# A change to a kernel

A Trainium2 kernel in Tile for eight cores. Each change is traced through the code before it is run; then its result is given, and at the end why.

## The inputs

From the reference program:

~~~python
kernel_name = 'mk_decoder_postln_d1_seqx_r4_b1d858'
~~~

The reference program's inputs, by name, type and shape, before any split over the cores:

~~~text
x: bfloat16 [4, 512, 512]
ctx_1024: bfloat16 [4, 512, 256]
L0_attn_W_in: bfloat16 [512, 2048]
L0_attn_conv_kernel: bfloat16 [1024, 1, 4]
L0_attn_conv_bias: bfloat16 [1024]
L0_attn_W_x: bfloat16 [1024, 160]
L0_attn_W_dt: bfloat16 [128, 1024]
L0_attn_b_dt: bfloat16 [1024]
L0_attn_W_out: bfloat16 [1024, 512]
L0_attn_A_log: bfloat16 [1024, 16]
L0_attn_D: bfloat16 [1024]
L0_xattn_Wq: bfloat16 [128, 256]
L0_xattn_bq: bfloat16 [128]
L0_xattn_Wk: bfloat16 [128, 256]
L0_xattn_bk: bfloat16 [128]
L0_ffn_weight: bfloat16 [512, 512]
L0_ffn_bias: bfloat16 [512]
~~~

## The kernel

This version passes the check below. Parts that the changes do not touch are left out, as marked.

~~~python
import numpy as np
from concourse import mybir
import concourse.bass as bass
from concourse.replica_groups import CoreAddress, logical_to_physical_core_id, get_dma_mask_from_physical
A = mybir.AluOpType
F = mybir.ActivationFunctionType
AX = mybir.AxisListType
POOL = mybir.EngineType.Pool
BF = mybir.dt.bfloat16
F32 = mybir.dt.float32
F16 = mybir.dt.float16
MAGIC = 12582912.0
# ... lines 13 to 31 left out
    to = logical_to_physical_core_id(base + target_rank, arm.node_id_4)
# ... lines 33 to 48 left out
class Plan:
    HOP = 0.15
    PEN = {"V": 8.0, "G": 2.0}
    def __init__(self, caps):
        self.ops, self.wr, self.rd, self.caps = [], {}, {}, caps
    def add(self, eng, cost, fn, r=(), w=(), due=0.0, lat=0.0, at=0.0, after=()):
        o = Op()
        o.engs = eng if isinstance(eng, dict) else {eng: cost}
        o.fn, o.due, o.lat, o.at = fn, due, lat, at
        o.bufs = [b for b in {id(b): b for b in (*r, *w) if isinstance(b, Buf)}.values()]
        deps = {id(d): d for d in after}
        for t in r:
            k = id(t) if isinstance(t, Buf) else t
            if k in self.wr:
                deps[id(self.wr[k])] = self.wr[k]
            self.rd.setdefault(k, []).append(o)
        for t in w:
            k = id(t) if isinstance(t, Buf) else t
            for d in self.rd.get(k, []) + ([self.wr[k]] if k in self.wr else []):
                if d is not o:
                    deps[id(d)] = d
            self.wr[k], self.rd[k] = o, []
        o.deps = list(deps.values())
        for b in o.bufs:
            b.users += 1
        o.end = None
        self.ops.append(o)
        return o
    def run(self):
# ... lines 78 to 82 left out
        while pend:
# ... lines 84 to 90 left out
            while progress:
                progress = False
                for e in free:
# ... lines 94 to 119 left out
                    o.end = o.fin + o.lat
# ... lines 121 to 132 left out
            if not cand:
                raise RuntimeError("plan is stuck %r" % [(o.fn.__code__.co_firstlineno, o.due, [b.tag for b in o.bufs if not b.held], [d.fn.__code__.co_firstlineno for d in o.deps if d.end is None]) for o in pend[:40]])
            now = min(cand)
        for o in order:
# ... lines 137 to 139 left out
            o.fn(o.eng)
        return order
def kernel(tc, ins, outs):
    nc = tc.nc
    V, S, G, T, SP = nc.vector, nc.scalar, nc.gpsimd, nc.tensor, nc.sync
    x, ctx = ins["x"], ins["ctx_1024"]
    NJ = 4
    ET = mybir.EngineType
    EN = {"V": V, "G": G}
    with tc.sbuf_pool(name="cst", bufs=1) as cp, tc.sbuf_pool(name="wrk", bufs=2) as wp, \
            tc.psum_pool(name="ps", bufs=1) as pp, tc.tile_pool(name="dr", bufs=1, space=bass.MemoryType.DRAM) as dp, \
            tc.manual_schedule(engines={ET.PE, ET.DVE, ET.Activation, ET.Pool}):
        caps = dict(d1=3, gen=2, yp=1, op=1, E=4, b=3, t1=2, so=3, qe=2, qo=2, p_=2, yz=2, mt=2, wf=1, pe=1, pn=1,
                    wT=1, wqz=1, atT=1, fA=1, fC=1, bA=1, bB=2, zs=2, zq=1, o3=1)
        P = Plan(caps)
        def PS(tag, shape=(128, 512), dt=F32):
            return Buf(tag, lambda: pp.tile(list(shape), dt, name=tag, tag=tag, bufs=caps[tag]))
        def SB(tag, shape, dt=BF):
            return Buf(tag, lambda: wp.tile(list(shape), dt, name=tag, tag=tag, bufs=caps[tag]))
        x_rows = cp.tile([128, 4, 512], BF, name="x_rows", tag="sxr")
        w_ih = cp.tile([128, 4, 512], BF, name="w_ih", tag="swin")
# ... lines 161 to 167 stand in the diff
        ck = cp.tile([128, 4, 4], BF, name="ck")
# ... lines 169 to 174 stand in the diff
        SP.dma_start(out=w_dt[:], in_=ins["L0_attn_W_dt"][:, :])
        bdt = cp.tile([1, 512], BF, name="bdt")
        SP.dma_start(out=bdt[:], in_=ins["L0_attn_b_dt"].rearrange("(o e) -> o e", o=1))
        alog = cp.tile([128, 4, 16], BF, name="alog")
        SP.dma_start(out=alog[:], in_=ins["L0_attn_A_log"].rearrange("(p j) n -> p j n", j=4))
        SP.dma_start(out=x_rows[:, 2:4, :], in_=X[:, 2:4, :])
        SP.dma_start(out=w_ig[:], in_=W[:, :, 1, bass.ds(half * 512, 512)])
        dvec = cp.tile([128, 4], BF, name="dvec")
        SP.dma_start(out=dvec[:], in_=ins["L0_attn_D"].rearrange("(p j) -> p j", j=4))
        w_out = cp.tile([128, 4, 512], BF, name="w_out")
        SP.dma_start(out=w_out[:], in_=ins["L0_attn_W_out"].rearrange("(p j) h -> p j h", j=4))
        fw = cp.tile([128, 4, 512], BF, name="fw")
        c_sb = cp.tile([128, 4, 256], BF, name="c_sb")
# ... lines 188 to 190 left out
        def late_loads(e):
            SP.dma_start(out=c_sb[:], in_=ctx[0].rearrange("(a p) c -> p a c", p=128))
            SP.dma_start(out=wq[:, 0, :], in_=ins["L0_xattn_Wq"][:, :])
            SP.dma_start(out=wq[:, 1, :], in_=ins["L0_xattn_Wk"][:, :])
            SP.dma_start(out=bqk[:, 0:1], in_=ins["L0_xattn_bq"].rearrange("(p o) -> p o", o=1))
            SP.dma_start(out=bqk[:, 1:2], in_=ins["L0_xattn_bk"].rearrange("(p o) -> p o", o=1))
            SP.dma_start(out=fw[:], in_=ins["L0_ffn_weight"].rearrange("(a p) d -> p a d", p=128))
            SP.dma_start(out=fb[:], in_=ins["L0_ffn_bias"][:].partition_broadcast(128))
        for t, tm in dict(x0=3.0, w_ih=5.3, ck=3.4, cb=3.4, w_x=6.0, w_dt=6.5, alog=6.7, x1=7.5, w_ig=9.0, w_out=10.5).items():
            P.add("DMA_" + t, 0.01, lambda e: None, w=[t], at=tm)
        idn = cp.tile([128, 128], BF, name="idn")
        G.memset(idn[:], 0.0)
        G.affine_select(out=idn[:], in_=idn[:], compare_op=A.not_equal, fill=1.0, base=0,
                        pattern=[[-1, 128]], channel_multiplier=1)
        idh = cp.tile([128, 128], BF, name="idh")
        G.tensor_scalar(idh[:], idn[:], 0.5, 0.0, A.mult, A.add)
        idf = cp.tile([128, 128], F16, name="idf")
        G.tensor_scalar(idf[:], idn[:], 1.0, 0.0, A.mult, A.add)
        onb = cp.tile([128, 128], BF, name="onb")
        V.memset(onb[:], 1.0)
        junk_w = cp.tile([128, 128], BF, name="junk_w")
        V.memset(junk_w[:], 0.0)
        eps = cp.tile([128, 1], F32, name="eps")
        V.memset(eps[:], EPS)
        ones = cp.tile([1, 256], BF, name="ones")
        V.memset(ones[:], 1.0)
        hid = cp.tile([128, 4, 516], BF, name="hid", tag="shid")
        V.memset(hid[:, :, 0:3], 0.0)
# ... lines 219 to 223 left out
        S.preload_act_table_set("silu_and_others")
        hA = S.partition_id() % 2
        gat = [nc.dram_tensor("gat0", [128, 8, 512], BF), cp.tile([128, 8, 512], BF, name="gat1")]
        pdt = [cp.tile([128, 256], BF, name=f"pdt{t}") for t in range(2)]
        rdt = [cp.tile([128, 256], BF, name=f"rdt{t}") for t in range(2)]
        pbc = [cp.tile([32, 256], BF, name=f"pbc{t}") for t in range(2)]
# ... lines 230 to 233 left out
        rcv = [t[:] for t in rdt + rbc + ryo + gat]
        xT = [cp.tile([128, 2, 2, 256], BF, name=f"xT{t}") for t in range(2)]
        diag = cp.tile([128, 4, 5, 128], BF, name="diag")
        cbf = cp.tile([128, 4], F32, name="cbf")
        hs = [cp.tile([128, 4, 2, 128], BF, name=f"hs{t}") for t in range(2)]
        Wh = w_ih[:].rearrange("p k (e j) -> p k j e", j=4)
# ... lines 240 to 247 left out
        Be = [cp.tile([128, 16, 128], BF, name=f"Be{t}") for t in range(2)]
        Cb = [cp.tile([128, 2, 16, 128], BF, name=f"Cb{t}") for t in range(2)]
        dB = [[cp.tile([128, 4, 128], BF, name=f"dB{t}_{q}") for q in range(4)] for t in range(2)]
        wu = [cp.tile([128, 4, 128], BF, name=f"wu{t}") for t in range(2)]
        bcs = [cp.tile([32, 256], BF, name=f"bcs{t}") for t in range(2)]
        bc_d = [dp.tile([2, 16, 128], BF, name=f"bc_d{t}") for t in range(2)]
        bb_d = [dp.tile([16, 128], BF, name=f"bb_d{t}") for t in range(2)]
        bcT = [cp.tile([128, 64], F32, name=f"bcT{t}") for t in range(2)]
        gT = [cp.tile([128, 128], BF, name=f"gT{t}") for t in range(2)]
        gb = [cp.tile([128, 128], BF, name=f"gb{t}") for t in range(2)]
        carry = [cp.tile([128, 16], BF, name=f"carry{j}") for j in range(NJ)]
        tmp0 = [cp.tile([128, 16], BF, name=f"tmp{j}") for j in range(NJ)]
        wT = Buf("wT", lambda: cp.tile([128, 4, 512], BF, name="wT", tag="sxr"))
        wqz = Buf("wqz", lambda: cp.tile([128, 4, 512], BF, name="wqz", tag="swin"))
        ctxT = [cp.tile([128, 512], BF, name=f"ctxT{c}") for c in range(2)]
        wqT = [cp.tile([128, 2, 128], BF, name=f"wqT{c}") for c in range(2)]
# ... lines 264 to 270 stand in the diff
                    pt = PS("gen", (128, 1024), BF)
                    def tr(e, kk=kk, pt=pt):
                        ptv = pt[:, 0:512].rearrange("p (k c) -> p k c", k=2)
                        for k in range(2):
                            for a in range(2):
                                T.transpose(ptv[:, k, a * 128:a * 128 + 128],
                                            x_rows[:, th * 2 + a, (kk * 2 + k) * 128:(kk * 2 + k) * 128 + 128], idn[:])
                    def ev(e, kk=kk, pt=pt):
                        ptv = pt[:, 0:512].rearrange("p (k c) -> p k c", k=2)
                        if e == "V":
                            V.tensor_copy(xT[th][:, kk], ptv)
                        else:
                            S.activation(xT[th][:, kk], ptv, F.Copy)
# ... lines 284 to 295 stand in the diff
            def hidden(th, j, due):
                t0 = th * 256
                hp = PS("d1" if not th else "gen")
# ... lines 299 to 305 stand in the diff
                def mm(e):
                    for k in range(4):
                        T.matmul(dst()[:, off:off + 256], diag[:, j, k, :], hid[:, j, t0 + k:t0 + k + 256], start=(k == 0), stop=(k == 3))
                return mm
            def silu(th, j, src, off):
                return lambda e: S.activation(hs[th][:, j].rearrange("p a k -> p k a"),
                                              src()[:, off:off + 256].rearrange("p (k a) -> p k a", a=2), F.Silu, bias=cbf[:, j:j + 1])
            def send_x(th, due):
                def fn(e):
                    for arm in tc.SwitchCoreId([POOL], n=128):
                        kw, m = route(arm, (arm.logical % 8) ^ 1)
# ... lines 317 to 354 stand in the diff
                        T.transpose(tp[:, a * 32:a * 32 + 32], bcs[th][:, a * 128:a * 128 + 128], idn[0:32, 0:32])
                P.add("PE", 0.15, tr, r=[f"bcs{th}"], w=[tp], due=due + 0.2)
                P.add("V", 0.13, lambda e: V.tensor_copy(bcT[th][:], tp[:, 0:64]), r=[tp], w=[f"bcT{th}"], due=due + 0.3)
                for q in range(4):
                    def mk(e, q=q):
                        EN[e].tensor_tensor(dB[th][q][:], idn[:].unsqueeze(1).to_broadcast([128, 4, 128]),
                                            bcT[th][:, 32 + q * 4:36 + q * 4].unsqueeze(2).to_broadcast([128, 4, 128]), A.mult)
                    P.add({"V": 0.6, "G": 0.99} if not th else {"G": 0.99, "V": 0.6}, 0, mk, r=[f"bcT{th}"], w=[f"dB{th}{q}"], due=due + 1 + q * 2)
                pr = cp.tile([128, 16], F32, name=f"pr{th}")
                gs = cp.tile([128, 1], F32, name=f"gs{th}")
                def gm(e):
                    V.tensor_tensor(pr[:], bcT[th][:, 0:16], bcT[th][:, 16:32], A.mult)
                    V.tensor_reduce(gs[:], pr[:], AX.X, A.add)
                    V.tensor_scalar(gT[th][:], idn[:], gs[:, 0:1], None, A.mult)
                P.add("V", 0.6, gm, r=[f"bcT{th}"], w=[f"gT{th}"], due=due + 7)
                gp = PS("gen")
                P.add("PE", 0.11, lambda e: T.matmul(gp[:, 0:128], onb[:], gT[th][:], start=True, stop=True), r=[f"gT{th}"], w=[gp], due=due + 7.5)
                P.add("V", 0.2, lambda e: V.tensor_copy(gb[th][:], gp[:, 0:128]), r=[gp], w=[f"gb{th}"], due=due + 8)
                P.add({"G": 1.11, "V": 0.34}, 0,
                      lambda e: EN[e].tensor_tensor(wu[th][:], u[th][:, :, 0, :], gb[th][:].unsqueeze(1).to_broadcast([128, 4, 128]), A.mult),
                      r=[f"gb{th}"] + [f"u{th}{j}" for j in range(NJ)], w=[f"wu{th}"], due=due + 9)
            def softplus(th, j0, n, due):
# ... lines 377 to 390 stand in the diff
                    S.activation(mt[:, 0:c], mt[:, 0:c], F.Exp, scale=-1.0)
                    S.activation(mt[:, 0:c], mt[:, 0:c], F.Ln, bias=1.0)
                P.add("A", 0.6 + 0.65 * n, ae, r=[dps, "lnexp"], w=[mt], due=due + 0.5)
                dc = dcat[th]
                def fin(e):
                    V.scalar_tensor_tensor(dc[:, js, 0:2, :], dps[:, 0:c].rearrange("p (j a k) -> p j a k", a=2, k=128), 0.0,
                                           mt[:, 0:c].rearrange("p (j a k) -> p j a k", a=2, k=128), A.max, A.add)
                P.add("V", 0.07 + 0.27 * n, fin, r=[dps, mt], w=[f"de{th}{j}" for j in range(j0, j0 + n)], due=due + 1)
                def fin2(e):
                    E_ = EN[e]
                    E_.tensor_tensor(dc[:, js, 2, :], dc[:, js, 0, :], dc[:, js, 1, :], A.add)
# ... lines 402 to 414 stand in the diff
                def tr(e):
                    for jj in range(n):
                        T.transpose(tp[:, jj * 128:jj * 128 + 128], u[th][:, j0 + jj, 1, :], idn[:])
# ... lines 418 to 430 stand in the diff
                hidden(1, j, 13.0 + j)
                P.add("PE", 0.5, conv(1, j, 0, (lambda j=j: cv1.t[:, j // 2, :]), (j % 2) * 256), r=[f"diag{j}", f"hid{j}0", f"hid{j}1"] + ([cv1] if j else []),
                      w=[cv1], due=13.5 + j)
            E, B_, SO, DS, Q, Y, Z, OP = {}, {}, {}, {}, {}, {}, {}, {}
            ex_last = {}
            E2P = (5, 7, 9, 11, 13)
            def thj(g):
                return g // 8, g // 2 % 4, g % 2
            def unit_a(g, after=()):
                th, j, h = thj(g)
                hs_ = slice(h * 8, h * 8 + 8)
                d = D(g)
                E[g] = SB("E", (128, 3, 8, 128))
                e2 = g in E2P
                for n in range(8):
                    o = P.add("A", 0.374 if e2 else 0.507, lambda e, n=n: S.activation(
                        E[g][:, 0:2, n, :] if e2 else E[g][:, :, n, :], dcat[th][:, j, 0:2] if e2 else dcat[th][:, j], F.Exp,
                        scale=aneg[:, j, h * 8 + n:h * 8 + n + 1]),
                              r=[f"d{th}{j}", f"de{th}{j}", "aneg", "lnexp"] + ([E[g]] if n else []), w=[E[g]] if n == 0 else [], due=d + n * 0.1, after=after)
                    ex_last.setdefault(g, []).append(o)
                if e2:
                    def ep(e):
                        G.tensor_tensor(E[g][:, 2, :, 1:128], E[g][:, 0, :, 1:128], E[g][:, 1, :, 1:128], A.mult)
                        G.memset(E[g][:, 2, :, 0:1], 0.0)
                    P.add("G", 2.2, ep, r=[E[g]], w=[f"E2{g}"], due=d + 3.5, after=ex_last[g])
# ... lines 456 to 462 stand in the diff
                    P.add("V", 0.09, lambda e: V.tensor_tensor(tmp0[j][:], a20[:, j, :], carry[j][:], A.mult),
                          r=["a20", f"carry{j}0", f"carry{j}1"], w=[f"tmp{j}"], due=d + 3)
                SO[g] = SB("so", (128, 8, 128))
                DS[g] = [PS("d1") for _ in range(2)]
                for q in range(2):
                    cs = slice(h * 8 + q * 4, h * 8 + q * 4 + 4)
                    P.add("PE", 0.43, lambda e, q=q, cs=cs: T.matmul(DS[g][q][:], uT[th][:, j, :], dB[th][h * 2 + q][:], start=True, stop=False),
                          r=[f"uT{th}{j}", f"dB{th}{h * 2 + q}"], w=[DS[g][q]], due=d + 3.5)
                for q in range(2):
                    cs = slice(h * 8 + q * 4, h * 8 + q * 4 + 4)
                    def dm(e, q=q, cs=cs):
                        if th:
                            T.matmul(DS[g][q][:].rearrange("p (n k) -> p n k", k=128)[:, :, 0], idn[:], tmp0[j][:, cs], start=False, stop=False)
                        T.matmul(DS[g][q][:], idn[:], t1[:, q * 4:q * 4 + 4], start=False, stop=True)
                    P.add("PE", 0.45, dm, r=[t1, DS[g][q]] + ([f"tmp{j}"] if th else []), w=[DS[g][q]], due=d + 4.1)
                    def sc(e, q=q):
                        V.tensor_tensor_scan(SO[g][:, q * 4:q * 4 + 4].rearrange("p n k -> p (n k)"),
                                             E[g][:, 2, q * 4:q * 4 + 4].rearrange("p n k -> p (n k)"), DS[g][q][:], 0.0, A.mult, A.add)
                    P.add("V", 1.12, sc, r=[DS[g][q], E[g]] + ([f"E2{g}"] if e2 else []) + ([SO[g]] if q else []), w=[SO[g]], due=d + 4.5)
            def unit_b(g):
                th, j, h = thj(g)
                hs_ = slice(h * 8, h * 8 + 8)
                d = D(g)
                Q[g] = [SB("qe", (128, 8, 128)), SB("qo", (128, 8, 128))]
                P.add({"G": 2.07, "V": 0.6}, 0, lambda e: EN[e].tensor_tensor(Q[g][1][:], SO[g][:], Cb[th][:, 1, hs_], A.mult),
                      r=[SO[g], f"Cb{th}"], w=[Q[g][1]], due=d + 7.0)
                p_ = SB("p_", (128, 8, 128))
                def pf(e):
                    if th:
                        V.tensor_tensor(p_[:, :, 0], E[g][:, 0, :, 0], carry[j][:, hs_], A.mult)
# ... lines 493 to 495 left out
                    V.tensor_tensor(p_[:, :, 1:128], E[g][:, 0, :, 1:128], SO[g][:, :, 0:127], A.mult)
                P.add("V", 0.7, pf, r=[SO[g], E[g]] + ([f"carry{j}{h}"] if th else []), w=[p_] + ([] if th else [f"carry{j}{h}"]), due=d + 7.0)
                P.add("V", 0.6, lambda e: V.tensor_tensor(Q[g][0][:], p_[:], Cb[th][:, 0, hs_], A.mult), r=[p_, f"Cb{th}"], w=[Q[g][0]], due=d + 7.5)
                i = g // 2
                if h == 0:
                    Y[i] = PS("yp")
                y = Y[i]
                def ym(e):
                    if h == 0:
                        T.matmul(y[:, 0:256], diag[:, j, 4, :], hsf(th, j), start=True, stop=False)
                        T.matmul(y[:, 0:128], idn[:], wu[th][:, j, :], start=False, stop=False)
                    for a in range(2):
                        for n in range(8):
                            T.matmul(y[:, a * 128:a * 128 + 128], idn[:], Q[g][a][:, n], start=False, stop=(h == 1 and n == 7 and a == 1))
                P.add("PE", 1.4, ym, r=[Q[g][0], Q[g][1], f"diagD{j}", f"hs{th}{j}", f"wu{th}"] + ([y] if h else []), w=[y], due=d + 9.0)
                if h:
                    Z[i] = SB("yz", (128, 256))
                    P.add("V", 0.34, lambda e: V.tensor_tensor(Z[i][:], y[:, 0:256], Gt[:, j, th].rearrange("p a k -> p (a k)"), A.mult),
                          r=[y, f"Gt{j}"], w=[Z[i]], due=d + 10.0)
                    if j == 0:
                        OP[th] = PS("op", (128, 4, 2, 128))
                        def xi_(e):
                            for b in range(2):
                                T.matmul(OP[th][:, 2 * b:2 * b + 2], idh[:], xT[th][:, b].rearrange("p k (t a) -> p k a t", a=2), start=True, stop=False)
                        P.add("PE", 0.8, xi_, r=[Z[i], f"xT{th}0", f"xT{th}1"], w=[OP[th]], due=d + 10.0)
                    def om(e):
                        for hb in range(4):
                            T.matmul(OP[th][:, hb].rearrange("p a k -> p (a k)"), w_out[:, j, hb * 128:hb * 128 + 128], Z[i][:],
                                     start=False, stop=(j == NJ - 1 and hb % 2 == 1))
                    P.add("PE", 0.8, om, r=[Z[i], "w_out", OP[th]], w=[OP[th]], due=d + 10.5)
            for g in range(3):
                unit_a(g)
            bd = D(3) - 0.5
            o_sl = P.add("A", 1.28, lambda e: S.preload_act_table_set("silu_and_others"), r=["lnexp"], w=["silu2"], due=bd,
                         after=ex_last[0] + ex_last[1] + ex_last[2] + [o for o in P.ops if "A" in o.engs])
            silus = []
            for j in range(NJ):
                gp = PS("gen")
                def gm(e, j=j, gp=gp):
                    for t in range(2):
                        for k in range(4):
                            T.matmul(gp[:, t * 256:t * 256 + 256], Wg[:, k, j, :], xT[t][:, k // 2, k % 2], start=(k == 0), stop=(k == 3))
                P.add("PE", 1.2, gm, r=["w_ig", "xT00", "xT01", "xT10", "xT11"], w=[gp], due=(bd - 4 if j < 2 else bd + 1), after=() if j < 2 else [o_sl])
                def gs_(e, j=j, gp=gp):
                    S.activation(Gt[:, j].rearrange("p f a k -> p f k a"), gp[:, 0:512].rearrange("p (f k a) -> p f k a", f=2, a=2), F.Silu)
                silus.append(P.add("A", 0.48, gs_, r=[gp, "silu2"], w=[f"Gt{j}"], due=bd + 0.1 + (0 if j < 2 else 1)))
            for j in range(NJ):
                silus.append(P.add("A", 0.36, silu(1, j, (lambda j=j: cv1.t[:, j // 2, :]), (j % 2) * 256), r=[cv1, "cbf", "silu2"], w=[f"hs1{j}"], due=bd + 0.5))
            o_l2 = P.add("A", 1.28, lambda e: S.preload_act_table_set("natural_log_exp_and_others"), w=["lnexp"], due=bd + 2, after=silus)
            xw = PS("gen")
            def wx1(e):
                for j in range(NJ):
                    T.matmul(xw[0:32, 256:512], w_x[:, j, 128:160], hsf(1, j), start=(j == 0), stop=(j == NJ - 1))
                for j in range(NJ):
                    T.matmul(xw[:, 0:256], w_x[:, j, 0:128], hsf(1, j), start=(j == 0), stop=(j == NJ - 1))
            P.add("PE", 1.4, wx1, r=[f"hs1{j}" for j in range(NJ)] + ["w_x"], w=[xw], due=bd + 4)
            def ev1(e):
                V.tensor_copy(pbc[1][:], xw[0:32, 256:512])
                V.tensor_copy(pdt[1][:], xw[:, 0:256])
            P.add("V", 0.66, ev1, r=[xw], w=["pbc1", "pdt1"], due=bd + 4.5)
            send_x(1, bd + 5)
            P.add("SP", 0.1, late_loads, w=["late"], due=14.0, at=14.0, lat=9.0)
            softplus(1, 0, 2, bd + 8)
            softplus(1, 2, 2, bd + 14)
            bc_ops(1, bd + 7)
            P.add("A", 0.15, lambda e: S.activation(a20[:], d20[:], F.Exp), r=["d200", "d202", "lnexp"], w=["a20"], due=bd + 17)
# ... lines 562 to 570 left out
            for a in range(4):
                P.add("V", 0.6, lambda e, a=a: V.tensor_reduce(wmx[:, a:a + 1], fw[:, a, :], AX.X, A.max, apply_absolute_value=True),
                      r=["late"], w=[f"wmx{a}"], due=S0 + a)
            def wsf(e):
                V.tensor_scalar(wsc[:], wmx[:], 1e-8, 1.0 / 127.0, A.max, A.mult)
                V.reciprocal(winv[:], wsc[:])
            P.add("V", 0.25, wsf, r=[f"wmx{a}" for a in range(4)], w=["wsc"], due=S0 + 5)
            for a in range(4):
                wf = SB("wf", (128, 512), F32)
                P.add({"G": 0.74, "V": 0.33}, 0, lambda e, a=a, wf=wf: EN[e].tensor_scalar(wf[:], fw[:, a, :], winv[:, a:a + 1], mag[:, 0:1], A.mult, A.add),
                      r=["wsc"], w=[wf], due=S0 + 8 + a * 6)
                P.add({"G": 0.66, "V": 0.33}, 0, lambda e, a=a, wf=wf: EN[e].tensor_scalar(wqz[:, a, :], wf[:], -MAGIC, wsc[:, a:a + 1], A.add, A.mult),
                      r=[wf, "wsc"] + [f"hid{j}1" for j in range(NJ)] + ([wqz] if a else []), w=[f"wqz{a}"] + ([] if a else [wqz]), due=S0 + 9 + a * 6)
                tp = PS("gen", (128, 1024), BF)
                def tr(e, a=a, tp=tp):
                    for kd in range(4):
                        T.transpose(tp[:, kd * 128:kd * 128 + 128], wqz[:, a, kd * 128:kd * 128 + 128], idn[:])
                P.add("PE", 0.43, tr, r=[f"wqz{a}", wqz], w=[tp], due=S0 + 10 + a * 6)
                P.add("A", 0.48, lambda e, a=a, tp=tp: S.activation(wT[:, :, a * 128:a * 128 + 128], tp[:, 0:512].rearrange("p (k o) -> p k o", k=4), F.Copy),
                      r=[tp, "xT00", "xT01", "xT10", "xT11"] + ([wT] if a else []), w=[f"wT{a}"] + ([] if a else [wT]), due=S0 + 11 + a * 6)
            bqf = cp.tile([128, 2], F32, name="bqf")
            P.add("V", 0.07, lambda e: V.tensor_copy(bqf[:], bqk[:]), r=["late"], w=["bqf"], due=S0)
            for c in range(2):
                tp = PS("gen", (128, 1024), BF)
                def tr(e, c=c, tp=tp):
                    for a in range(4):
                        T.transpose(tp[:, a * 128:a * 128 + 128], c_sb[:, a, c * 128:c * 128 + 128], idn[:])
                    for w in range(2):
                        T.transpose(tp[:, 512 + w * 128:640 + w * 128], wq[:, w, c * 128:c * 128 + 128], idn[:])
                P.add("PE", 0.65, tr, r=["late"], w=[tp], due=S0 + c * 3)
                P.add("A", 0.48, lambda e, c=c, tp=tp: S.activation(ctxT[c][:], tp[:, 0:512], F.Copy), r=[tp], w=[f"ctxT{c}"], due=S0 + 1 + c * 3)
                P.add("V", 0.2, lambda e, c=c, tp=tp: V.tensor_copy(wqT[c][:], tp[:, 512:768].rearrange("p (w d) -> p w d", w=2)),
                      r=[tp], w=[f"wqT{c}"], due=S0 + 1 + c * 3)
            for w in range(2):
                qp = PS("gen")
                def mm(e, w=w, qp=qp):
                    for c in range(2):
                        T.matmul(qp[:], wqT[c][:, w, :], ctxT[c][:], start=(c == 0), stop=(c == 1))
                P.add("PE", 0.86, mm, r=["ctxT0", "ctxT1", "wqT0", "wqT1"], w=[qp], due=S0 + 8 + w * 3)
                P.add("A", 0.57, lambda e, w=w, qp=qp: S.activation(qk[w][:], qp[:], F.Identity, bias=bqf[:, w:w + 1]),
                      r=[qp, "bqf"], w=[f"qk{w}"], due=S0 + 9 + w * 3)
            rsum = cp.tile([128, 4, 4], F32, name="rsum")
            rmean = cp.tile([128, 4], F32, name="rmean")
            for m in range(4):
                ad = S0 + 15 + m * 7
                ep = PS("gen")
# ... lines 617 to 620 left out
                P.add("PE", 1.7, lambda e, m=m, ep=ep: T.matmul(ep[:], qk[0][:, m * 128:m * 128 + 128], qk[1][:], start=True, stop=True),
                      r=["qk0", "qk1"], w=[ep], due=ad)
                P.add("V", 0.6, lambda e, ep=ep, nm=nm: V.tensor_reduce(nm[:], ep[:], AX.X, A.max, negate=True), r=[ep], w=[f"nm{m}"], due=ad + 1)
                P.add("A", 0.66, lambda e, ep=ep, nm=nm, sm=sm, pe=pe: S.activation(pe[:], ep[:], F.Exp, bias=nm[:, 0:1], accum_out=sm[:, 0:1]),
                      r=[ep, f"nm{m}", "lnexp"], w=[pe], due=ad + 2)
                P.add("V", 0.1, lambda e, rs=rs, sm=sm: V.reciprocal(rs[:], sm[:]), r=[pe], w=[f"rs{m}"], due=ad + 2.5)
                P.add({"G": 0.74, "V": 0.26}, 0, lambda e, rs=rs, pe=pe, pn=pn: EN[e].tensor_scalar(pn[:], pe[:], rs[:, 0:1], 1.0, A.mult, A.mult),
                      r=[pe, f"rs{m}"], w=[pn], due=ad + 3)
                rp = PS("gen")
                def rsm_(e, pn=pn, rp=rp):
                    for a in range(4):
                        T.matmul(rp[:, a:a + 1], pn[:, a * 128:a * 128 + 128], onb[:, 0:1], start=True, stop=True)
                P.add("PE", 0.25, rsm_, r=[pn], w=[rp], due=ad + 3.5)
                P.add("V", 0.07, lambda e, m=m, rp=rp: V.tensor_copy(rsum[:, m, :], rp[:, 0:4]), r=[rp], w=[f"rsum{m}"], due=ad + 4)
                tp = PS("gen", (128, 1024), BF)
                def tr(e, pn=pn, tp=tp):
                    for a in range(4):
                        T.transpose(tp[:, a * 128:a * 128 + 128], pn[:, a * 128:a * 128 + 128], idn[:])
                P.add("PE", 0.43, tr, r=[pn], w=[tp], due=ad + 4)
                P.add("A", 0.48, lambda e, m=m, tp=tp: S.activation(atT[:, :, m * 128:m * 128 + 128], tp[:, 0:512].rearrange("p (a m) -> p a m", a=4), F.Copy),
                      r=[tp] + [f"Gt{j}" for j in range(NJ)] + ([atT] if m else []), w=[f"atT{m}"] + ([] if m else [atT]), due=ad + 5)
            def center(e):
                V.tensor_reduce(rmean[:], rsum[:].rearrange("p m a -> p a m"), AX.X, A.add)
                V.tensor_scalar(rmean[:], rmean[:], -1.0 / 512, -1.0 / 512, A.mult, A.add)
            P.add("V", 0.3, center, r=[f"rsum{m}" for m in range(4)], w=["rmean"], due=S0 + 42)
            for a in range(4):
                P.add({"G": 0.74, "V": 0.22}, 0, lambda e, a=a: EN[e].tensor_scalar(atT[:, a, :], atT[:, a, :], rmean[:, a:a + 1], 1.0, A.add, A.mult),
                      r=["rmean", atT] + [f"atT{m}" for m in range(4)], w=[f"atc{a}"], due=S0 + 43 + a)
            def tail(th, due):
# ... lines 650 to 657 left out
                def part(dst, sel, hs2, tok, eng):
                    def f(e):
                        d_ = dst[:, hs2]
                        if eng == "A":
                            S.activation(d_, op[:, hs2, bass.ds(1 - hA if sel else hA, 1), :].rearrange("p h o k -> p h (o k)"), F.Copy)
# ... lines 663 to 675 left out
                P.add("G", 0.5, snd, r=[t + "py0", t + "py1"], w=[t + "ryo"], due=nx(), lat=1.6)
                r2 = PS("gen")
                def rm(src, first):
                    def f(e):
                        for k in range(4):
                            T.matmul(r2[:], src[:, k, :], atT[:, k, :], start=(first and k == 0), stop=False)
                        for k in range(4):
                            T.matmul(r2[:, k * 128:k * 128 + 128], src[:, k, :], idn[:], start=False, stop=(not first and k == 3))
                    return f
                ac = [f"atc{a}" for a in range(4)]
                P.add("PE", 1.7, rm(own[th], True), r=[t + "ow0", t + "ow1", atT] + ac, w=[r2], due=nx())
                P.add("PE", 1.7, rm(ryo[th], False), r=[t + "ryo", r2, atT] + ac, w=[r2], due=nx())
                zs, zq = SB("zs", (128, 4, 128)), SB("zq", (128, 4, 128))
                P.add({"V": 0.33, "G": 1.1}, 0, lambda e: EN[e].tensor_tensor(zs[:], own[th][:], ryo[th][:], A.add),
                      r=[t + "ow0", t + "ow1", t + "ryo"], w=[zs], due=nx(0))
                P.add("A", 0.53, lambda e: S.activation(zq[:], zs[:], F.Square), r=[zs], w=[zq], due=nx(0))
                def sm_(e):
                    for i, src in enumerate((zs, zq)):
                        for k in range(4):
                            T.matmul(op[:, 0, 0, i:i + 1], src[:, k, :], onb[:, 0:1], start=(k == 0), stop=(k == 3))
                P.add("PE", 0.5, sm_, r=[zs, zq, op], w=[op], due=nx(0))
                msq, ms, v1 = small("msq"), small("ms"), small("v1")
                def e1(e):
                    S.activation(msq[:], op[:, 0, 0, 0:1], F.Square, scale=1.0 / 512)
                    S.activation(ms[:], op[:, 0, 0, 1:2], F.Copy, scale=1.0 / 512)
# ... lines 701 to 706 left out
                P.add("A", 0.66, lambda e: S.activation(sq[:].rearrange("p k t -> p (k t)"), r2[:], F.Square, scale=512.0 ** -0.5, accum_out=var2[:, 0:1]),
                      r=[r2], w=[sq, t + "var2"], due=nx())
                def f2(e):
                    S.activation(r_[:], v1[:], F.Ln, scale=EPS, bias=var2[:, 0:1])
                    S.activation(sg[:], r_[:], F.Exp, scale=0.5)
                    S.activation(r_[:], r_[:], F.Exp, scale=-0.5)
                P.add("A", 0.6, f2, r=[t + "v1", t + "var2"], w=[t + "sg"], due=nx(0))
                am, s0, xi, xs = small("am"), small("s0"), small("xi"), small("xs")
                def f3(e):
                    V.tensor_reduce(am[:], r2[:], AX.X, A.max, apply_absolute_value=True)
                    V.tensor_scalar(am[:], am[:], 1.0 / 127.0, None, A.mult)
                P.add("V", 0.8, f3, r=[r2], w=[t + "am"], due=nx(0))
                def f4(e):
                    V.scalar_tensor_tensor(s0[:], sg[:], 1e-12, am[:], A.mult, A.max)
# ... lines 721 to 723 left out
                P.add("V", 0.73, lambda e: V.tensor_scalar(xh[:], r2[:], xi[:, 0:1], HALF_MAGIC, A.mult, A.add), r=[r2, t + "xi"], w=[xh], due=nx())
# ... lines 725 to 735 left out
                P.add("V", 0.33, lambda e: V.tensor_scalar(xqT[1][:], tp2[:, 256:512], -HALF_MAGIC, None, A.add), r=[tp2], w=[xqT[1]], due=nx(0))
# ... lines 737 to 742 left out
                P.add("V", 0.66, lambda e: V.scalar_tensor_tensor(r3[:], y3[:], xs[:, 0:1], xb[:], A.mult, A.add), r=[y3, xb], w=[r3], due=nx())
# ... lines 744 to 753 left out
                P.add("V", 0.46, lambda e: V.tensor_scalar(o3[:], r3[:], mv[:, 0:1], rstd[:, 0:1], A.subtract, A.mult),
                      r=[r3, t + "rstd"], w=[o3], due=nx())
# ... lines 756 to 774 left out
~~~

## The check

Each version is built for the chip and then run in the instruction-level simulator with its race detector on. The run must end, and the outputs must be finite and agree with the reference within bounds. A version can fail by a data race, a semaphore race, a deadlock, NaN or inf, wrong values, a read of memory that it has not written, or a refusal by the build. The simulator fills memory that was never written with NaN and refuses most reads of bytes that still belong to an earlier tile. Tile gives a tile its slot at its first write; tiles of one tag take their slots in the order in which the code first writes them, while other ready work may be reordered; a deadlock over slots is found when the kernel is built. The race detector takes semaphore waits and drains, with what follows from them, as order. Queue order serves between TensorE's matmuls and transposes, except in the row-tile case below; on another engine it does not order a compute instruction's write after an earlier compute instruction's read, whatever the distance. It also counts as data races, when nothing orders them, two engines on one PSUM bank and 32-partition quadrant, reads included; two matmuls from different row tiles of one tiling mode into one bank and quadrant; and two Pool instructions in which different Q7 cores both read or both write the same 16 partitions, the cores being counted from each operand's start partition. A wait on an engine's compute instruction covers its earlier compute instructions. Most reads of SBUF or PSUM bytes last written under another tensor's name are refused, padding included.

## Change 1, to the kernel above

~~~diff
--- before.py
+++ after.py
@@ -161,7 +161,6 @@
         w_ig = cp.tile([128, 4, 512], BF, name="w_ig", tag="sig")
         X = x[0].rearrange("(a p) h -> p a h", p=128)
         W = ins["L0_attn_W_in"].rearrange("(k p) (g e) -> p k g e", p=128, g=2)
-        S.dma_start(out=x_rows[:, 0:2, :], in_=X[:, 0:2, :])
         pid = SP.partition_id()
         half = pid % 2
         SP.dma_start(out=w_ih[:], in_=W[:, :, 0, bass.ds(half * 512, 512)])
@@ -169,6 +168,7 @@
         S.dma_start(out=ck[:], in_=ins["L0_attn_conv_kernel"].rearrange("(p j) o k -> p j (o k)", j=4))
         cb = cp.tile([128, 4], BF, name="cb")
         S.dma_start(out=cb[:], in_=ins["L0_attn_conv_bias"].rearrange("(p j) -> p j", j=4))
+        S.dma_start(out=x_rows[:, 0:2, :], in_=X[:, 0:2, :])
         w_x = cp.tile([128, 4, 160], BF, name="w_x")
         S.dma_start(out=w_x[:], in_=ins["L0_attn_W_x"].rearrange("(p j) d -> p j d", j=4))
         w_dt = cp.tile([128, 512], BF, name="w_dt")
@@ -264,7 +264,7 @@
         qk = [cp.tile([128, 512], F32, name=f"qk{w}", tag=f"qk{w}") for w in range(2)]
         with tc.collective(replica_groups=[list(range(8))], shared_outs=rcv, sems=6) as cc:
             jw = pp.tile([128, 512], F32, name="gen", tag="gen", bufs=caps["gen"])
-            for _ in range(18):
+            for _ in range(22):
                 T.matmul(jw[:, 0:128], onb[:], junk_w[:], start=True, stop=True)
             def x_transposes(th):
                 for kk in range(2):
@@ -284,12 +284,17 @@
                     P.add("PE", 0.43, tr, r=[f"x{th}"], w=[pt], due=th * 9.0)
                     P.add("V" if kk else "A", 0.33 if kk else 0.48, ev, r=[pt], w=[f"xT{th}{kk}"], due=th * 9.0 + 0.5)
             x_transposes(0)
+            def warm(e):
+                for _ in range(14):
+                    T.matmul(jw[:, 0:128], onb[:], junk_w[:], start=True, stop=True)
+            jw = PS("yp")
+            P.add("PE", 0.8, warm, r=["xT00", "xT01"], w=[jw], due=0.6)
             P.add("V", 0.07, lambda e: V.tensor_copy(cbf[:], cb[:]), r=["cb"], w=["cbf"], due=1.0)
             for j in range(NJ):
                 def dg(e, j=j):
                     for k in range(4):
-                        V.tensor_scalar(diag[:, j, k, :], idn[:], ck[:, j, k:k + 1], None, A.mult)
-                P.add("V", 0.65, dg, r=["ck"], w=[f"diag{j}"], due=1.0 + j * 1.5)
+                        EN[e].tensor_scalar(diag[:, j, k, :], idn[:], ck[:, j, k:k + 1], None, A.mult)
+                P.add("V" if j < 3 else "G", 0.65 if j < 3 else 2.3, dg, r=["ck"], w=[f"diag{j}"], due=0.1 + j * 0.8)
                 def dd(e, j=j):
                     G.tensor_scalar(diag[:, j, 4, :], idn[:], dvec[:, j:j + 1], None, A.mult)
                 P.add("G", 0.6, dd, r=["w_out"], w=[f"diagD{j}"], due=20.0 + j)
@@ -299,7 +304,7 @@
                 def mm(e):
                     for k in range(4):
                         T.matmul(hp[:, 0:256], Wh[:, k, j, :], xT[th][:, k // 2, k % 2], start=(k == 0), stop=(k == 3))
-                P.add("PE", 0.5, mm, r=["w_ih", f"xT{th}0", f"xT{th}1"], w=[hp], due=due)
+                P.add("PE", 0.45, mm, r=["w_ih", f"xT{th}0", f"xT{th}1"], w=[hp], due=due)
                 P.add("V", 0.33, lambda e: V.tensor_copy(hid[:, j, 3 + t0:259 + t0], hp[:, 0:256]), r=[hp], w=[f"hid{j}{th}"], due=due + 0.5)
             def conv(th, j, due, dst, off):
                 t0 = th * 256
@@ -317,38 +322,56 @@
                         cc.remote_dma(rbc[th][:], pbc[th][:], remote_sem=cc.sems[th], dma_engine_mask=low(m, 2), **kw)
                         cc.remote_dma(rdt[th][:], pdt[th][:], remote_sem=cc.sems[th], dma_engine_mask=low(m, 8), **kw)
                     cc.wait_inc(cc.sems[th], 10, acquire=[rdt[th][:], rbc[th][:]])
-                P.add("G", 0.5, fn, r=[f"pbc{th}", f"pdt{th}"], w=[f"rx{th}"], due=due, lat=1.7)
+                P.add("G", 0.5, fn, r=[f"pbc{th}", f"pdt{th}"], w=[f"rx{th}"], due=due, lat=2.4)
             def hsf(th, j):
                 return hs[th][:, j].rearrange("p a k -> p (a k)")
             dt_ps, bc_ps = PS("yp"), PS("gen")
             for j in range(NJ):
                 hidden(0, j, 1.0 + j)
                 vp = PS("d1")
-                P.add("PE", 0.5, conv(0, j, 0, (lambda vp=vp: vp.t), 0), r=[f"diag{j}", f"hid{j}0"], w=[vp], due=1.5 + j)
-                P.add("A", 0.36, silu(0, j, (lambda vp=vp: vp.t), 0), r=[vp, "cbf"], w=[f"hs0{j}"], due=2.0 + j)
+                P.add("PE", 0.45, conv(0, j, 0, (lambda vp=vp: vp.t), 0), r=[f"diag{j}", f"hid{j}0"], w=[vp], due=2.2 + j)
+                P.add("A", 0.36, silu(0, j, (lambda vp=vp: vp.t), 0), r=[vp, "cbf"], w=[f"hs0{j}"], due=2.7 + j)
                 def wx(e, j=j):
+                    T.matmul(dt_ps[:, 0:256], w_x[:, j, 0:128], hsf(0, j), start=(j == 0), stop=(j == NJ - 1))
                     T.matmul(bc_ps[0:32, 0:256], w_x[:, j, 128:160], hsf(0, j), start=(j == 0), stop=(j == NJ - 1))
-                    T.matmul(dt_ps[:, 0:256], w_x[:, j, 0:128], hsf(0, j), start=(j == 0), stop=(j == NJ - 1))
-                P.add("PE", 0.3, wx, r=[f"hs0{j}", "w_x"] + ([bc_ps, dt_ps] if j else []), w=[bc_ps, dt_ps], due=2.5 + j)
+                P.add("PE", 0.25, wx, r=[f"hs0{j}", "w_x"] + ([bc_ps, dt_ps] if j else []), w=[bc_ps, dt_ps], due=3.4 + j)
             P.add("A", 0.26, lambda e: S.activation(pbc[0][:], bc_ps[0:32, 0:256], F.Copy), r=[bc_ps], w=["pbc0"], due=7.0)
             P.add("V", 0.33, lambda e: V.tensor_copy(pdt[0][:], dt_ps[:, 0:256]), r=[dt_ps], w=["pdt0"], due=7.0)
             send_x(0, 7.0)
             o_ld = P.add("A", 1.28, lambda e: S.preload_act_table_set("natural_log_exp_and_others"),
-                         r=[f"hs0{j}" for j in range(NJ)], w=["lnexp"], due=8.0)
+                         r=[f"hs0{j}" for j in range(NJ)] + ["pbc0"], w=["lnexp"], due=8.0)
             P.add("A", 0.2, lambda e: S.activation(aneg[:], alog[:], F.Exp), r=["alog", "lnexp"], w=["aneg_e"], due=8.0)
             P.add("V", 0.1, lambda e: V.tensor_scalar(aneg[:], aneg[:], -1.0, None, A.mult), r=["aneg_e"], w=["aneg"], due=8.0)
             def bc_ops(th, due):
                 P.add("V", 0.2, lambda e: V.tensor_tensor(bcs[th][:], pbc[th][:], rbc[th][:], A.add),
                       r=[f"rx{th}", f"pbc{th}"], w=[f"bcs{th}"], due=due)
                 def dma(e):
-                    SP.dma_start(out=bb_d[th][:, :], in_=bcs[th][0:16, 0:128])
+                    if th:
+                        SP.dma_start(out=bb_d[th][:, :], in_=bcs[th][0:16, 0:128])
                     SP.dma_start(out=bc_d[th].rearrange("a n k -> n a k"), in_=bcs[th][16:32, :].rearrange("q (a k) -> q a k", a=2))
-                    SP.dma_start(out=Be[th][:].rearrange("p n k -> p (n k)"),
-                                 in_=bb_d[th].rearrange("n k -> (n k)").partition_broadcast(128))
-                    SP.dma_start(out=Cb[th][:].rearrange("p a n k -> p (a n k)"),
-                                 in_=bc_d[th].rearrange("a n k -> (a n k)").partition_broadcast(128))
-                P.add("SP", 0.3, dma, r=[f"bcs{th}"], w=[f"Be{th}"], due=due, lat=6.0)
-                P.add("SP", 0.3, lambda e: None, r=[f"Be{th}"], w=[f"Cb{th}"], due=due, lat=3.0)
+                    if th:
+                        SP.dma_start(out=Be[th][:].rearrange("p n k -> p (n k)"),
+                                     in_=bb_d[th].rearrange("n k -> (n k)").partition_broadcast(128))
+                    for a in (1, 0):
+                        SP.dma_start(out=Cb[th][:, a].rearrange("p n k -> p (n k)"),
+                                     in_=bc_d[th][a].rearrange("n k -> (n k)").partition_broadcast(128))
+                if th:
+                    P.add("SP", 0.3, dma, r=[f"bcs{th}"], w=[f"Be{th}"], due=due, lat=6.0)
+                    P.add("SP", 0.3, lambda e: None, r=[f"Be{th}"], w=[f"Cb{th}"], due=due, lat=3.0)
+                else:
+                    P.add("SP", 0.3, dma, r=[f"bcs{th}"], w=[f"Cb{th}"], due=due, lat=7.5)
+                    for q in range(4):
+                        qp = PS("d1" if q < 2 else "gen")
+                        def bm(e, q=q, qp=qp):
+                            for n in range(4):
+                                T.matmul(qp[:, n * 128:n * 128 + 128], idn[0:32, q * 4 + n:q * 4 + n + 1].to_broadcast([32, 128]), bcs[th][:, 0:128],
+                                         start=True, stop=True)
+                        P.add("PE", 0.26, bm, r=[f"bcs{th}"], w=[qp], due=due + 0.3 + (q // 2) * 5)
+                        dst = Be[th][:, q * 4:q * 4 + 4].rearrange("p n k -> p (n k)")
+                        P.add({"V": 0.6} if q < 2 else {"A": 0.6}, 0, lambda e, qp=qp, dst=dst: S.activation(dst, qp[:], F.Copy) if e == "A" else V.tensor_copy(dst, qp[:]),
+                              r=[qp], w=[f"Beq{q}"], due=due + 0.6 + (q // 2) * 5)
+                    for h in range(2):
+                        P.add("X", 0.01, lambda e: None, r=[f"Beq{2 * h}", f"Beq{2 * h + 1}"], w=[f"Be0{h}"], due=due)
                 tp = PS("gen", (128, 1024), BF)
                 def tr(e):
                     for a in range(2):
@@ -377,14 +400,23 @@
                 dps = PS("d1" if not th else "gen")
                 js = slice(j0, j0 + n)
                 c = n * 256
+                if n == 1:
+                    wj1 = w_dt[:].rearrange("p (e j) -> p j e", j=4)[:, j0, :]
+                    def ma(e):
+                        T.matmul(dps[:, 0:256], bdt[:].rearrange("o (e j) -> o j e", j=4)[:, j0, :], ones[:], start=True, stop=False)
+                        T.matmul(dps[:, 0:256], wj1, pdt[th][:], start=False, stop=False)
+                    P.add("PE", 0.25, ma, r=["w_dt", f"pdt{th}"], w=[dps], due=due - 1)
                 def mm(e):
+                    if n == 1:
+                        T.matmul(dps[:, 0:256], wj1, rdt[th][:], start=False, stop=True)
+                        return
                     for jj in range(n):
                         o = dps[:, jj * 256:jj * 256 + 256]
                         wj = w_dt[:].rearrange("p (e j) -> p j e", j=4)[:, j0 + jj, :]
                         T.matmul(o, bdt[:].rearrange("o (e j) -> o j e", j=4)[:, j0 + jj, :], ones[:], start=True, stop=False)
                         T.matmul(o, wj, pdt[th][:], start=False, stop=False)
                         T.matmul(o, wj, rdt[th][:], start=False, stop=True)
-                P.add("PE", 0.65 * n, mm, r=["w_dt", f"pdt{th}", f"rx{th}"], w=[dps], due=due)
+                P.add("PE", 0.4 * n if n > 1 else 0.13, mm, r=["w_dt", f"pdt{th}", f"rx{th}"] + ([dps] if n == 1 else []), w=[dps], due=due)
                 mt = SB("mt", (128, 512), F32)
                 def ae(e):
                     S.activation(mt[:, 0:c], dps[:, 0:c], F.Abs)
@@ -402,13 +434,13 @@
                     if th:
                         E_.tensor_tensor(d20[:, js, :], aneg[:, js, :], dc[:, js, 2, 0:1].to_broadcast([128, n, 16]), A.mult)
                     E_.memset(dc[:, js, 2, 0:1], BIG)
-                P.add({"V": 0.2 + 0.13 * n, "G": 0.4 + 0.3 * n} if not th else {"G": 0.4 + 0.3 * n, "V": 0.2 + 0.13 * n}, 0, fin2,
+                P.add({"V": 0.2 + 0.13 * n} if not th and j0 == 0 else {"V": 0.2 + 0.13 * n, "G": 0.4 + 0.3 * n} if not th else {"G": 0.4 + 0.3 * n, "V": 0.2 + 0.13 * n}, 0, fin2,
                       r=[f"de{th}{j}" for j in range(j0, j0 + n)] + (["aneg"] if th else []),
                       w=[f"d{th}{j}" for j in range(j0, j0 + n)] + ([f"d20{j0}"] if th else []), due=due + 1.2)
                 def fin3(e):
                     EN[e].tensor_tensor(u[th][:, js].rearrange("p j a k -> p j (a k)"), dc[:, js, 0:2, :].rearrange("p j a k -> p j (a k)"),
                                         hs[th][:, js].rearrange("p j a k -> p j (a k)"), A.mult)
-                P.add({"V": 0.07 + 0.27 * n, "G": 0.56 * n} if not th else {"G": 0.56 * n, "V": 0.07 + 0.27 * n}, 0, fin3,
+                P.add({"V": 0.07 + 0.27 * n} if not th and j0 == 0 else {"V": 0.07 + 0.27 * n, "G": 0.56 * n} if not th else {"G": 0.56 * n, "V": 0.07 + 0.27 * n}, 0, fin3,
                       r=[f"de{th}{j}" for j in range(j0, j0 + n)] + [f"hs{th}{j}" for j in range(j0, j0 + n)],
                       w=[f"u{th}{j}" for j in range(j0, j0 + n)], due=due + 1.3)
                 tp = PS("gen", (128, 1024), BF)
@@ -418,13 +450,13 @@
                 P.add("PE", 0.11 * n, tr, r=[f"u{th}{j}" for j in range(j0, j0 + n)], w=[tp], due=due + 1.7)
                 P.add("V", 0.06 + 0.07 * n, lambda e: V.tensor_copy(uT[th][:, js, :], tp[:, 0:n * 128].rearrange("p (j e) -> p j e", e=128)),
                       r=[tp], w=[f"uT{th}{j}" for j in range(j0, j0 + n)], due=due + 2)
-            T0, ST = 16.0, 4.6
+            T0, ST = 13.5, 4.6
             def D(g):
                 return T0 + ST * g
-            softplus(0, 0, 1, 8.5)
-            softplus(0, 1, 2, D(0) + 4.0)
-            softplus(0, 3, 1, D(0) + 8.0)
-            bc_ops(0, 9.0)
+            softplus(0, 0, 1, 8.0)
+            bc_ops(0, 10.0)
+            softplus(0, 1, 1, D(0) + 4.0)
+            softplus(0, 2, 2, D(0) + 8.0)
             x_transposes(1)
             cv1 = PS("op", (128, 2, 512))
             for j in range(NJ):
@@ -456,7 +488,7 @@
                 B_[g] = SB("b", (128, 8, 128))
                 P.add({"V": 0.6, "G": 2.07} if g == 0 else {"G": 2.07, "V": 0.6}, 0,
                       lambda e: EN[e].tensor_tensor(B_[g][:], Be[th][:, hs_], u[th][:, j, 0, :].unsqueeze(1).to_broadcast([128, 8, 128]), A.mult),
-                      r=[f"Be{th}", f"u{th}{j}"], w=[B_[g]], due=d + 1.0)
+                      r=[f"Be{th}" if th else f"Be0{h}", f"u{th}{j}"], w=[B_[g]], due=d + 1.0)
                 t1 = SB("t1", (128, 8, 128))
                 P.add("V", 0.6, lambda e: V.tensor_tensor(t1[:], E[g][:, 1], B_[g][:], A.mult), r=[E[g], B_[g]], w=[t1], due=d + 4.0, after=ex_last[g])
                 if th and h == 0:
~~~

### Trace

1. The diff in order.
- The `x_rows[:, 0:2, :]` load moves behind `ck` and `cb` on the Activation queue.
- The direct junk matmuls go from 18 to 22.
- A planned op `warm` writes a new `jw = PS("yp")`.
- `dg` takes its engine from the plan; j=3 goes to "G". Due times change.
- PE costs and the `send_x` latency change; `wx` swaps its two matmuls; `o_ld` also reads `pbc0`.
- `bc_ops`: for th=0, `bb_d` and the DMA into `Be` give way to four PE broadcasts through `qp` (tags "d1", "gen") with copies into `Be[0]`. `Cb` loads as two DMAs for both th. New tokens `Beq{q}` and `Be0{h}`.
- `softplus`: for n == 1 the bias and `pdt` matmuls split off as `ma`. For th=0, j0=0, `fin2` and `fin3` are pinned to V.
- `T0` is 13.5. The calls become `softplus(0,0,1)`, `bc_ops(0)`, `softplus(0,1,1)`, `softplus(0,2,2)`; before, `bc_ops(0)` came after all three softplus calls.
- `unit_a` reads `Be0{h}` when th=0.

2. The x load. Can a transpose read `x_rows` before it lands? The DMA is still traced before any planned op, and Tile makes the readers of `x_rows` wait on its completion. The plan's `x0` time of 3.0 is only an estimate. Nothing fails here.

3. `warm` and `jw`. Which object does the closure see? The direct loop runs at once with the raw "gen" tile; `warm` runs in `P.run()`, after the name is bound to the Buf. The Buf is sliced the same way as `gp[:, 0:128]`. Operands `onb` and `junk_w` have their memsets. Each matmul has start=True and nobody reads the result. The next "yp" tile, `dt_ps`, is written by TensorE too, so a slot handover orders two TensorE writes in one queue. Is a slot cycle possible? `warm` depends only on `xT00` and `xT01`, neither of which needs "yp". It closes.

4. `dg` on Pool. `idn`, `ck` and `diag` are all SBUF, so the ban on Pool touching PSUM does not apply. `dd` has the same operand form, a bf16 [128,1] pointer scalar. `diag3` is the token `conv(0, 3)` reads, and Tile adds the semaphore.

5. `wx`. j=0 has start=True in both banks, j=3 has stop=True in both. `dt_ps` is tag "yp" and `bc_ps` is tag "gen": two different banks. By the Trainium skill's PSUM page a start clears the written-bits only of its own bank and quadrants, so the swap harms neither group.

6. The broadcasts. `idn[0:32, c:c+1].to_broadcast([32, 128])` with c = q*4+n: q=0, n=0 gives c=0; q=1, n=2 gives c=6; q=3, n=3 gives c=15. The stationary operand has ones only in row c, so every output partition gets `bcs[0][c, 0:128]`, which is what the old `Be` held. Four slices of 128 fp32 fill one 2 KiB bank. Each is a single matmul with start=True; clearing bits leaves the earlier slices' data. All start at partition 0, so there is one row tile. Copies into `Be[0][:, q*4:q*4+4]` run on V for q=0,1 and A for q=2,3. `Be00` covers q=0,1 (n 0..7, matching h=0), `Be01` covers q=2,3. Both are added before `unit_a`, so the reads find their writers.

7. `Cb`. `bc_d[th]` is [2,16,128]; index a gives [16,128], flattened to 2048 and broadcast into `Cb[th][:, a]`, also 2048 per partition. The two destinations are disjoint, and Tile orders the DRAM write before both reads. `bb_d[0]` is neither written nor read now.

8. `softplus` with n=1. `ma` writes `dps` with start=True, then `pdt`; `mm` reads and writes `dps`, adds `rdt`, stop=True. The plan orders them, and `dps` owns its bank between them. `wj1` is bound inside the call. The sum is unchanged.

9. The call order. `Plan.add` resolves dependencies when an op is added: `if k in self.wr: deps[...] = self.wr[k]`. A read token with no writer yet gives no dependency. So which tokens does `bc_ops(0)` read that are only written later? `pbc0`, `rx0` and `bcs0` are written earlier or inside. But the last op of `bc_ops` is
`EN[e].tensor_tensor(wu[th][:], u[th][:, :, 0, :], ...)` with `r=[f"gb{th}"] + [f"u{th}{j}" for j in range(NJ)]`.
The tokens are `u00`, `u01`, `u02`, `u03`. Their writer is `fin3`, `w=[f"u{th}{j}" for j in range(j0, j0 + n)]`.

10. By hand: `softplus(0, 0, 1)` adds `fin3` writing `u00`. `bc_ops(0)` then adds `wu0`: `u00` has a writer, so there is a dependency; `u01`, `u02`, `u03` are not in `self.wr`, so there is none. `self.rd` records `wu0` under each. Next `softplus(0, 1, 1)` adds `fin3` writing `u01`; the write branch runs `for d in self.rd.get(k, [])` and finds `wu0`. So this `fin3` depends on `wu0`. `softplus(0, 2, 2)` does the same for `u02` and `u03`.

11. Could timing still save it? No. The reversed edges force `wu0` before the `fin3` of j=1, 2, 3 on every schedule. The functions are then called in plan order, and Tile takes its dependencies from that order: the read comes first, and the later writes wait for it as write-after-read. There is no race and no cycle, because `wu0` needs only `gb0` and `u00`.

12. What does `wu0` read? `u[0][:, :, 0, :]`, 4 × 128 bf16 per partition, of which `u[0][:, 1:4, 0, :]`, 3 × 128, is not yet written. The only printed writer of `u` is `fin3`. The allocation of `u` is in left-out lines 240 to 247; no printed line fills it otherwise. For th=1, `bc_ops(1)` still follows both softplus calls, so only th=0 is hit.

13. Other readers: the transposes into `uT` and `B_` in `unit_a` are added after their `fin3`, so they are sound. `dB`, `gT` and `gb` read only `bcT`.

14. Weighing: the PSUM, DMA and engine changes all close. The reordering in step 10 is certain on every schedule: `wu0` consumes three quarters of its `u[0]` input before anything has written it. The first thing met is that read of unwritten SBUF. The NaN it carries into `wu[0]` and the `ym` matmul is its consequence, and an alternative label if the simulator names only the value. The forecast is a failure by a read of memory never written.

Verdict before the run: it reads memory that it has not written, or goes out of bounds (chance of passing: 4 in 100).

### Result

The version read memory that it had not written, or went out of bounds.

~~~text
concourse.bass_interp.WorkerFailure: Worker process crashed during simulation: 1 (exit code 1), 4 (exit code 1), 5 (exit code 1), 6 (exit code 1), 7 (exit code 1), 8 (exit code 1)
Worker 1 raised RuntimeError: Attempt to read data for sbuf tensor u0_192 (id: 59) accessed memory that's partially uninitialized
(The other workers' errors are in this exception's `raised`, and on stderr.)
~~~

## Trying a fix

Steps 9 to 12 found it. The tensor `u0_192` in worker 1's message is `u[0]`; "partially uninitialized" fits `u00` written and `u01` to `u03` not. A repair must add the `wu0` op after all `fin3` writers; moving that op alone keeps `bc_ops(0, 10.0)` early.

~~~diff
--- before.py
+++ after.py
@@ -394,4 +394,7 @@
                 P.add("PE", 0.11, lambda e: T.matmul(gp[:, 0:128], onb[:], gT[th][:], start=True, stop=True), r=[f"gT{th}"], w=[gp], due=due + 7.5)
                 P.add("V", 0.2, lambda e: V.tensor_copy(gb[th][:], gp[:, 0:128]), r=[gp], w=[f"gb{th}"], due=due + 8)
+                if th:
+                    wu_op(th, due)
+            def wu_op(th, due):
                 P.add({"G": 1.11, "V": 0.34}, 0,
                       lambda e: EN[e].tensor_tensor(wu[th][:], u[th][:, :, 0, :], gb[th][:].unsqueeze(1).to_broadcast([128, 4, 128]), A.mult),
@@ -458,4 +461,5 @@
             softplus(0, 1, 1, D(0) + 4.0)
             softplus(0, 2, 2, D(0) + 8.0)
+            wu_op(0, 10.0)
             x_transposes(1)
             cv1 = PS("op", (128, 2, 512))
~~~

With all four `u0` tokens and `gb0` already written when `wu0` is added, the plan puts it behind every `fin3`, and still before the `ym` that reads it. No tile or slot is added. The first `ym` now waits for `softplus(0, 2, 2)`, which needs nothing from `ym`, so no cycle is visible. The risks are the left-out planner and a second fault in the broadcasts or the new order that this read hid. Chance of passing: 85 in 100.

The patched version passed the check.

The pass confirms that adding `wu0` after every `fin3` of th=0 cures the fault, in the simulator only, since the patched version was not run on a chip. The patch adds no order beyond the reads that `wu0` makes, and gives up no part of the change: `bc_ops(0, 10.0)` keeps its early place. For th=1, `wu_op` is still called inside `bc_ops`, after both `softplus` calls, so no other printed place needs mending.

## Why change 1 failed

The rule is in `Plan.add`: a read gives a dependency only `if k in self.wr`, so a writer added later is made to follow the reader, and Tile takes its order from the same sequence. Before the change, `bc_ops(0, 9.0)` stood after all three `softplus` calls, which protected these lines. By the code, a chip would be harmed too (not run): `wu[0]` would take leftover SBUF bytes, and `ym` adds it into the output.

The trace in hindsight. The forecast before the first run was right. Steps 9 to 11 decided it, and the recount agrees: 3 × 128 of the 4 × 128 bf16 per partition were unwritten. Step 13 is loose in saying that `dB`, `gT` and `gb` read only `bcT`: `dB` and `gT` also read `idn`, and `gb` is copied from `gp`. Step 12 rested on left-out lines for the allocation of `u`; the message shows that nothing else had filled all of it by the read. Step 14 left open whether the simulator would name only a NaN value; it refused the read itself. The patched version's pass, which keeps `warm`, the broadcasts, the split `Cb` loads and `ma`, agrees with the closures of steps 2 to 8 in the simulator only.

To carry over. When a change moves a call that adds ops to a planner which resolves reads at add time, check for every token the moved ops read that its writer has already been added; a read added before its writer gives no dependency and turns the later write into one that waits for the read.
